# A change to a kernel

A Trainium2 kernel in Tile. Each change is traced through the code before it is run; then its result is given, and at the end why.

## The kernel

This version passes the check below.

~~~python
import math
from contextlib import ExitStack
import concourse.bass as bass
import concourse.tile as tile
from concourse import mybir
from concourse.masks import make_identity
from concourse._compat import with_exitstack
F32 = mybir.dt.float32
F32R = mybir.dt.float32r
BF16 = mybir.dt.bfloat16
I32 = mybir.dt.int32
AF = mybir.ActivationFunctionType
ALU = mybir.AluOpType
PSUM = bass.MemoryType.PSUM
DRAM = bass.MemoryType.DRAM
EPS = 1e-5
HEADS = 8
FAR = 2.0**120
@with_exitstack
def kernel_body(ctx: ExitStack, tc: tile.TileContext, t: dict, out: bass.AP):
    nc = tc.nc
    x, adj, x_turned, adj_turned = t["x"], t["adj"], t["x_turned"], t["adj_turned"]
    B, N, D = x.shape
    P = 128
    NQ = N // P
    ND = D // P
    HD = D // HEADS
    HPC = P // HD
    NG = HEADS // HPC
    DFF = t["L0_gnn_W1"].shape[1]
    NF = DFF // P
    SCALE = 1.0 / math.sqrt(HD)
    const = ctx.enter_context(tc.tile_pool(name="const", bufs=1))
    work = ctx.enter_context(tc.tile_pool(name="work", bufs=2))
    small = ctx.enter_context(tc.tile_pool(name="small", bufs=4))
    ps_s = ctx.enter_context(tc.tile_pool(name="ps_s", bufs=3, space=PSUM))
    ps_t = ctx.enter_context(tc.tile_pool(name="ps_t", bufs=2, space=PSUM))
    ps_a = ctx.enter_context(tc.tile_pool(name="ps_a", bufs=1, space=PSUM))
    ps_l = ctx.enter_context(tc.tile_pool(name="ps_l", bufs=2, space=PSUM))
    dram = ctx.enter_context(tc.tile_pool(name="dram", bufs=4, space=DRAM))
    ctx.enter_context(nc.allow_non_contiguous_dma(reason="biases, once"))
    mask_order = [(0, 0), (1, 0)]
    for b in range(B):
        mask_order += [(b + 2, 0), (b, 1)]
    mask_order = [g for g in mask_order if g[0] < B]
    residual, edges, inputs = {}, {}, {}
    def fetch_input(b):
        if b < B:
            xT = work.tile([P, ND, N], F32, tag="xT0", name=f"xT_{b}_0", bufs=1)
            nc.sync.dma_start(out=xT, in_=x_turned[b].rearrange("(c p) n -> p c n", p=P))
            inputs[b] = xT
    def fetch_residual(b):
        if b < B:
            x_t = work.tile([P, NQ, D], F32, tag="x", name=f"x_{b}", bufs=1)
            nc.sync.dma_start(out=x_t, in_=x[b].rearrange("(c p) d -> p c d", p=P))
            residual[b] = x_t
    def fetch_edges():
        if mask_order:
            b, layer = mask_order.pop(0)
            edges[b, layer] = []
            for i in range(NQ):
                for source in (adj, adj_turned) if layer == 0 else (adj,):
                    a = work.tile([P, N], I32, tag="adj", name=f"adj_{b}_{layer}_{i}", bufs=4)
                    nc.sync.dma_start(out=a, in_=source[b, i * P : (i + 1) * P, :])
                    edges[b, layer].append(a)
    ident = const.tile([P, P], F32, name="ident")
    make_identity(nc, ident)
    others = const.tile([P, P], BF16, name="others")
    nc.vector.tensor_scalar(others, ident, 0.0, None, ALU.is_equal)
    neg_half = const.tile([P, 1], F32, name="neg_half")
    nc.gpsimd.memset(neg_half, -0.5)
    def weight(name):
        w = t[name]
        k, m = w.shape
        w_t = const.tile([P, k // P, m], F32, name=f"w_{name}")
        nc.sync.dma_start(out=w_t, in_=w.rearrange("(c p) m -> p c m", p=P))
        return w_t
    def spread(name, start=0, size=D):
        v = t[name]
        v_t = const.tile([P, size], F32, name=f"s_{name}")
        src = bass.AP(tensor=v.tensor, offset=v.offset + start, ap=[[0, P], [1, size]])
        nc.sync.dma_start(out=v_t, in_=src)
        return v_t
    def column(name, start=0, size=D):
        v_t = const.tile([P, size // P], F32, name=f"c_{name}_{start}")
        nc.sync.dma_start(out=v_t, in_=t[name][start : start + size].rearrange("(c p) -> p c", p=P))
        return v_t
    fetch_input(0)
    wqkv = weight("L0_gnn_Wqkv")
    fetch_edges()
    proj = [
        (
            [wqkv[:, :, i * D : (i + 1) * D] for i in range(3)],
            column("L0_gnn_bqkv", 0),
            column("L0_gnn_bqkv", D),
            spread("L0_gnn_bqkv", 2 * D),
        )
    ]
    wo, bo, ffn, norms = [], [], [], []
    def later_weights():
        wo.append(weight("L0_gnn_Wo"))
        bo.append(spread("L0_gnn_bo"))
        norms.append((spread("L0_gnn_ln1_g"), spread("L0_gnn_ln1_b")))
        norms.append((spread("L0_gnn_ln2_g"), spread("L0_gnn_ln2_b")))
        fetch_residual(0)
        ffn.append((weight("L0_gnn_W1"), column("L0_gnn_b1", 0, DFF)))
        ffn.append((weight("L0_gnn_W2"), spread("L0_gnn_b2")))
        proj.append(
            (
                [weight(f"L1_gnn_W{c}") for c in "qkv"],
                column("L1_gnn_bq"),
                column("L1_gnn_bk"),
                spread("L1_gnn_bv"),
            )
        )
        wo.append(weight("L1_gnn_Wo"))
        bo.append(spread("L1_gnn_bo"))
    turn, share = [0], [3]
    newest = [None]
    def evict_weights(dst, src):
        turn[0] += share[0]
        if turn[0] >= 8:
            turn[0] -= 8
            nc.vector.tensor_copy(dst, src)
        else:
            nc.scalar.copy(dst, src)
    def statistics(y, n):
        st = small.tile([P, 6], F32, tag="st", name=f"st_{n}")
        mv = small.tile([P, 2], F32, tag="mv", name=f"mv_{n}")
        rs = small.tile([P, 1], F32, tag="rs", name=f"rs_{n}")
        nc.vector.bn_stats(st, y)
        nc.vector.bn_aggr(mv, st)
        nc.gpsimd.tensor_scalar(rs, mv[:, 1:2], EPS, None, ALU.add)
        nc.gpsimd.tensor_tensor(rs, rs, neg_half, ALU.pow)
        return mv, rs
    def norm(dst, y, n):
        mv, rs = statistics(y, n)
        nc.vector.tensor_scalar(dst, y, mv[:, 0:1], rs, ALU.subtract, ALU.mult)
    def norm_affine(dst, y, g, b, n):
        mv, rs = statistics(y, n)
        c = small.tile([P, D], F32, tag="cent", name=f"cent_{n}", bufs=2)
        nc.vector.scalar_tensor_tensor(c, y, mv[:, 0:1], g, ALU.subtract, ALU.mult)
        nc.vector.scalar_tensor_tensor(dst, c, rs, b, ALU.mult, ALU.add)
    def plus_row(src, row, n):
        r = small.tile([P, D], F32, tag="xb", name=f"xb_{n}", bufs=2)
        nc.gpsimd.tensor_tensor(r, src, row, ALU.add)
        return r
    def transpose_chunk(dst, src, i, n):
        ps = ps_l.tile([P, ND, P], F32, tag="l", name=f"psT_{n}_{i}")
        for c in range(ND):
            nc.tensor.transpose(ps[:, c, :], src[:, c * P : (c + 1) * P], ident)
        nc.scalar.copy(dst[:, :, i * P : (i + 1) * P], ps)
    def directed_mask(b):
        m = work.tile([P, NQ, N], BF16, tag="m", name=f"m1_{b}", bufs=3)
        for i, a in enumerate(edges.pop((b, 1))):
            nc.vector.tensor_scalar(m[:, i, :], a, 0.0, -FAR, ALU.is_equal, ALU.mult)
        fetch_edges()
        return m
    def symmetric_mask(b):
        m = work.tile([P, NQ, N], BF16, tag="m", name=f"m0_{b}", bufs=3)
        rows = edges.pop((b, 0))
        for i in range(NQ):
            out_of, into = rows[2 * i : 2 * i + 2]
            here = slice(i * P, (i + 1) * P)
            nc.vector.tensor_scalar(m[:, i, :], out_of, 0.0, -FAR, ALU.is_le, ALU.mult)
            nc.vector.scalar_tensor_tensor(m[:, i, :], into, 0.0, m[:, i, :], ALU.is_le, ALU.mult)
            nc.gpsimd.tensor_tensor(m[:, i, here], m[:, i, here], others, ALU.mult)
            yield 0.1
        fetch_edges()
        masks[b] = m
    def queries_keys(xT, layer, n):
        (wq, wk, _), bq, bk, _ = proj[layer]
        halves = []
        for w, bias, name in ((wq, bq, "q"), (wk, bk, "k")):
            d = dram.tile([2, D, N], F32, tag=f"d{name}", name=f"d{name}_{n}")
            halves.append(d)
        for c in range(ND):
            for w, bias, name, d in ((wq, bq, "q", halves[0]), (wk, bk, "k", halves[1])):
                ps = ps_l.tile([P, N], F32, tag="l", name=f"ps{name}_{n}_{c}")
                for i in range(ND):
                    nc.tensor.matmul(
                        ps, w[:, i, c * P : (c + 1) * P], xT[:, i, :], start=(i == 0), stop=(i == ND - 1)
                    )
                y = work.tile([P, N], F32, tag="lo", name=f"lo{name}_{n}_{c}", bufs=3)
                hi = work.tile([P, N], F32R, tag="hi", name=f"hi{name}_{n}_{c}", bufs=3)
                nc.scalar.activation(y, ps, AF.Identity, bias=bias[:, c : c + 1])
                nc.vector.tensor_copy(hi, y)
                nc.gpsimd.tensor_tensor(y, y, hi.bitcast(F32), ALU.subtract)
                nc.sync.dma_start(out=d[0, c * P : (c + 1) * P, :], in_=hi.bitcast(F32))
                nc.sync.dma_start(out=d[1, c * P : (c + 1) * P, :], in_=y)
                yield 1.7
        return halves
    def values(xT, v, i, layer, n):
        wv, bv = proj[layer][0][2], proj[layer][3]
        ps = ps_l.tile([P, 2, D], F32, tag="l", name=f"psV_{n}_{i}")
        for c in range(2):
            for k in range(ND):
                nc.tensor.matmul(
                    ps[:, c, :],
                    xT[:, k, (i + c) * P : (i + c + 1) * P],
                    wv[:, k, :],
                    start=(k == 0),
                    stop=(k == ND - 1),
                )
        nc.vector.tensor_tensor(v[:, i : i + 2, :], ps, bv[:, None, :].to_broadcast([P, 2, D]), ALU.add)
    def attention(dq, dk, v, mask, n):
        total = work.tile([P, NQ, HEADS], F32, tag="sum", name=f"sum_{n}")
        top = work.tile([P, NQ, HEADS], F32, tag="top", name=f"top_{n}")
        cT = []
        for g in range(NG):
            pTs = []
            for j in range(HPC):
                h = g * HPC + j
                here = slice(h * HD, (h + 1) * HD)
                qs = work.tile([P, N], F32R, tag="qs", name=f"qs_{n}_{h}", bufs=3)
                ks = work.tile([P, N], F32R, tag="ks", name=f"ks_{n}_{h}", bufs=3)
                for a in range(2):
                    half = slice(a * 2 * HD, (a + 1) * 2 * HD)
                    nc.sync.dma_start(
                        out=qs[half, :].bitcast(F32),
                        in_=dq[a, here, :][None, :, :].to_broadcast([2, HD, N]),
                    )
                    newest[0] = nc.sync.dma_start(out=ks[half, :].bitcast(F32), in_=dk[:, here, :])
                pT = work.tile([P, NQ, N], F32, tag="pT", name=f"pT_{n}_{h}", bufs=4)
                pTs.append(pT)
                for i in range(NQ):
                    s = ps_s.tile([P, N], F32, tag="s", name=f"psS_{n}_{h}_{i}")
                    nc.tensor.matmul(s, qs[:, i * P : (i + 1) * P], ks, start=True, stop=True)
                    p = work.tile([P, N], F32, tag="p", name=f"p_{n}_{h}_{i}", bufs=5)
                    nc.vector.tensor_tensor_reduce(
                        out=p, in0=s, in1=mask[:, i, :], scale=-SCALE, scalar=3e38,
                        op0=ALU.add, op1=ALU.min, accum_out=top[:, i, h : h + 1],
                    )
                    nc.scalar.activation(
                        p, p, AF.Exp, bias=top[:, i, h : h + 1], scale=-1.0, accum_out=total[:, i, h : h + 1]
                    )
                    ps = ps_t.tile([P, NQ, P], F32, tag="t", name=f"psP_{n}_{h}_{i}")
                    for k in range(NQ):
                        nc.tensor.transpose(ps[:, k, :], p[:, k * P : (k + 1) * P], ident)
                    evict_weights(pT[:, :, i * P : (i + 1) * P], ps)
                    yield 0.66
            acc = ps_a.tile([P, N], F32, tag="a", name=f"psA_{n}_{g}")
            for k in range(NQ):
                for j in range(HPC):
                    h = g * HPC + j
                    nc.tensor.matmul(
                        acc[j * HD : (j + 1) * HD, :],
                        v[:, k, h * HD : (h + 1) * HD],
                        pTs[j][:, k, :],
                        start=(k == 0),
                        stop=(k == NQ - 1),
                    )
            c = work.tile([P, N], F32, tag="cT", name=f"cT_{n}_{g}", bufs=4)
            nc.scalar.copy(c, acc)
            inv = small.tile([P, NQ, HPC], F32, tag="inv", name=f"inv_{n}_{g}", bufs=2)
            nc.vector.reciprocal(inv, total[:, :, g * HPC : (g + 1) * HPC])
            rec = work.tile([P, NQ, HPC, HD], F32, tag="rec", name=f"rec_{n}_{g}", bufs=1)
            nc.gpsimd.tensor_copy(rec, inv[:, :, :, None].to_broadcast([P, NQ, HPC, HD]))
            r = ps_l.tile([P, N], F32, tag="l", name=f"psR_{n}_{g}")
            for i in range(NQ):
                nc.tensor.transpose(r[:, i * P : (i + 1) * P], rec[:, i].rearrange("p h d -> p (h d)"), ident)
            nc.vector.tensor_tensor(c, c, r, ALU.mult)
            cT.append(c)
            yield 4.2
        return cT, top
    def project(cT, i, layer, n):
        ps = ps_l.tile([P, N], F32, tag="l", name=f"psO_{n}_{i}")
        for k in range(NG):
            nc.tensor.matmul(
                ps[:, :D], cT[k][:, i * P : (i + 1) * P], wo[layer][:, k, :], start=(k == 0), stop=(k == NG - 1)
            )
        return ps[:, :D]
    turned, masks, heads, attended, first, second, hidden = {}, {}, {}, {}, {}, {}, {}
    def first_queries(b):
        share[0] = 4
        heads[b] = yield from queries_keys(inputs[b], 0, f"{b}_0")
    def first_values(b):
        xT = inputs.pop(b)
        v = work.tile([P, NQ, D], F32, tag="v", name=f"v_{b}_0", bufs=3)
        for i in range(0, NQ, 2):
            values(xT, v, i, 0, f"{b}_0")
            yield 1.7
        heads[b].append(v)
        fetch_input(b + 1)
    def attend(b, layer):
        q, k, v = heads.pop(b)
        attended[b] = yield from attention(q, k, v, masks.pop(b), f"{b}_{layer}")
    def first_norm(b):
        x_t = residual.pop(b)
        cT, _ = attended.pop(b)
        share[0] = 0
        x1 = work.tile([P, NQ, D], F32, tag="x1", name=f"x1_{b}", bufs=1)
        for i in range(NQ):
            xb = plus_row(x_t[:, i, :], bo[0], f"{b}_0_{i}")
            y = project(cT, i, 0, f"{b}_0")
            r = small.tile([P, D], F32, tag="y", name=f"y_{b}_{i}", bufs=2)
            nc.vector.tensor_tensor(r, y, xb, ALU.add)
            norm_affine(x1[:, i, :], r, *norms[0], f"{b}_1_{i}")
            nc.gpsimd.tensor_tensor(x_t[:, i, :], x_t[:, i, :], norms[1][1], ALU.add)
            yield 0.9
        first[b] = (x_t, x1)
    def expand(b):
        x1 = first[b][1]
        share[0] = 4
        w1, b1 = ffn[0]
        x1T = work.tile([P, ND, N], F32, tag="xT", name=f"xT_{b}_1")
        for i in range(NQ):
            transpose_chunk(x1T, x1[:, i, :], i, f"{b}_1")
        yield 0.9
        hT = work.tile([P, NF, N], F32, tag="hT", name=f"hT_{b}", bufs=1)
        for f in range(NF):
            ps = ps_l.tile([P, N], F32, tag="l", name=f"psH_{b}_{f}")
            for c in range(ND):
                nc.tensor.matmul(
                    ps, w1[:, c, f * P : (f + 1) * P], x1T[:, c, :], start=(c == 0), stop=(c == ND - 1)
                )
            nc.scalar.activation(hT[:, f, :], ps, AF.Relu, bias=b1[:, f : f + 1])
            yield 1.7
        hidden[b] = hT
    def contract(b):
        x_t, x1 = first.pop(b)
        share[0] = 0
        hT = hidden.pop(b)
        w2, b2 = ffn[1]
        x2 = work.tile([P, NQ, D], F32, tag="x2", name=f"x2_{b}")
        x2T = work.tile([P, ND, N], F32, tag="xT", name=f"xT_{b}_2")
        for i in range(NQ):
            ps = ps_l.tile([P, N], F32, tag="l", name=f"psF_{b}_{i}")
            for f in range(NF):
                nc.tensor.matmul(
                    ps[:, :D], hT[:, f, i * P : (i + 1) * P], w2[:, f, :], start=(f == 0), stop=(f == NF - 1)
                )
            x1b = plus_row(x1[:, i, :], b2, f"{b}_1_{i}")
            r = small.tile([P, D], F32, tag="y", name=f"yf_{b}_{i}", bufs=2)
            nc.vector.tensor_tensor(r, ps[:, :D], x1b, ALU.add)
            z = small.tile([P, D], F32, tag="z", name=f"z_{b}_{i}", bufs=2)
            norm_affine(z, r, norms[1][0], x_t[:, i, :], f"{b}_2_{i}")
            norm(x2[:, i, :], z, f"{b}_3_{i}")
            yield 3.4
            if i >= 2:
                transpose_chunk(x2T, x2[:, i - 2, :], i - 2, f"{b}_2")
                yield 0.22
        fetch_residual(b + 1)
        second[b] = x2
        v = work.tile([P, NQ, D], F32, tag="v", name=f"v_{b}_1", bufs=3)
        values(x2T, v, 0, 1, f"{b}_1")
        yield 1.7
        turned[b] = x2T, v
    def second_heads(b):
        masks[b] = directed_mask(b)
        x2 = second[b]
        share[0] = 4
        x2T, v = turned.pop(b)
        for i in range(2, NQ):
            transpose_chunk(x2T, x2[:, i, :], i, f"{b}_2")
        yield 0.45
        heads[b] = yield from queries_keys(x2T, 1, f"{b}_1")
        values(x2T, v, 2, 1, f"{b}_1")
        yield 1.7
        heads[b].append(v)
    def finish(b):
        x2 = second.pop(b)
        cT, top = attended.pop(b)
        share[0] = 0 if b < B - 2 else 4
        for i in range(NQ):
            x2b = plus_row(x2[:, i, :], bo[1], f"{b}_2_{i}")
            y = project(cT, i, 1, f"{b}_1")
            nan = small.tile([P, 1], F32, tag="nan", name=f"nan_{b}_{i}")
            nc.gpsimd.tensor_scalar(nan, top[:, i, 0:1], FAR * SCALE / 2, 3e38, ALU.is_ge, ALU.mult)
            nc.gpsimd.tensor_scalar(nan, nan, 3e38, 0.0, ALU.mult, ALU.mult)
            r = small.tile([P, D], F32, tag="y", name=f"yl_{b}_{i}", bufs=2)
            nc.vector.scalar_tensor_tensor(r, y, nan, x2b, ALU.add, ALU.add)
            o = small.tile([P, D], F32, tag="o", name=f"o_{b}_{i}", bufs=2)
            norm(o, r, f"{b}_4_{i}")
            nc.sync.dma_start(out=out[b, i * P : (i + 1) * P, :], in_=o)
            yield 0.9
    COST = {first_norm: 3.6, expand: 14.5, contract: 15.7, second_heads: 9.0, finish: 3.6, symmetric_mask: 0.4, first_queries: 6.8, first_values: 3.4}
    def piece(f, b, *args):
        return [(COST.get(f, 29.5), f(b, *args))] if 0 <= b < B else []
    def beside(*sides):
        cost = [sum(c for c, _ in side) for side in sides]
        todo = [[g for _, g in side] for side in sides]
        done = [0.0] * len(sides)
        while any(todo):
            k = min((k for k in range(len(sides)) if todo[k]), key=lambda k: done[k] / cost[k])
            try:
                c = next(todo[k][0])
                done[k] += c
                yield c
            except StopIteration:
                todo[k].pop(0)
    def joined(*sides):
        cost = sum(c for side in sides for c, _ in side)
        return [(cost, beside(*[side for side in sides if side]))] if cost else []
    for b in range(-3, B + 1):
        attention_side = piece(attend, b, 1) + piece(attend, b + 2, 0)
        dense_side = (
            piece(first_norm, b + 1)
            + piece(finish, b - 1)
            + joined(piece(expand, b + 1), piece(symmetric_mask, b + 3))
            + piece(contract, b + 1)
            + piece(second_heads, b + 1)
            + piece(first_queries, b + 3)+piece(first_values, b+3)
        )
        for step, _ in enumerate(beside(*[side for side in (attention_side, dense_side) if side])):
            if b == -2 and step == 32:
                with tc.issue_after(newest[0].ins):
                    later_weights()
_WEIGHTS = ["L0_gnn_Wqkv", "L0_gnn_Wo", "L0_gnn_W1", "L0_gnn_W2", "L1_gnn_Wq", "L1_gnn_Wk", "L1_gnn_Wv", "L1_gnn_Wo"]
_INS = [
    "x", "adj", "L0_gnn_bqkv", "L0_gnn_bo", "L0_gnn_ln1_g", "L0_gnn_ln1_b", "L0_gnn_b1", "L0_gnn_b2",
    "L0_gnn_ln2_g", "L0_gnn_ln2_b", "L1_gnn_bq", "L1_gnn_bk", "L1_gnn_bv", "L1_gnn_bo",
]
def kernel(**inputs):
    import numpy as _np
    import concourse.bacc as _bacc
    import concourse.tile as _tile
    from concourse import mybir as _mybir
    from concourse.bass_utils import run_bass_kernel_spmd as _run
    nc = _bacc.Bacc("TRN2", target_bir_lowering=False, num_devices=1)
    arrays, args = {}, {}
    for name in _INS + _WEIGHTS:
        a = _np.asarray(inputs[name])
        a = _np.ascontiguousarray(a.T if name in _WEIGHTS else a)
        arrays[f"in_{name}_dram"] = a
        if name in ("x", "adj"):
            arrays[f"in_{name}_turned_dram"] = _np.ascontiguousarray(a.transpose(0, 2, 1))
    for name, a in arrays.items():
        args[name[3:-5]] = nc.dram_tensor(name, a.shape, _mybir.dt.from_np(a.dtype), kind="ExternalInput").ap()
    out = nc.dram_tensor("out_0_dram", arrays["in_x_dram"].shape, _mybir.dt.float32, kind="ExternalOutput").ap()
    with _tile.TileContext(nc, schedule_with_timeline_sim=True) as tc:
        kernel_body(tc, args, out)
    r = _run(nc, [arrays], core_ids=[0])
    return r.results[0]["out_0_dram"]
~~~

## The check

Each version is built for the chip and then run in the instruction-level simulator with its race detector on. The run must end, and the outputs must be finite and agree with the reference within bounds. A version can fail by a data race, a semaphore race, a deadlock, NaN or inf, wrong values, a read of memory that it has not written, or a refusal by the build. The simulator fills memory that was never written with NaN and refuses most reads of bytes that still belong to an earlier tile. Tile gives a tile its slot at its first write; tiles of one tag take their slots in the order in which the code first writes them, while other ready work may be reordered; a deadlock over slots is found when the kernel is built.

## Change 1, to the kernel above

~~~diff
--- before.py
+++ after.py
@@ -1,5 +1,5 @@
 import math
-from contextlib import ExitStack
+from contextlib import ExitStack, nullcontext
 import concourse.bass as bass
 import concourse.tile as tile
 from concourse import mybir
@@ -116,7 +116,7 @@
         wo.append(weight("L1_gnn_Wo"))
         bo.append(spread("L1_gnn_bo"))
     turn, share = [0], [3]
-    newest = [None]
+    newest = [None, None]
     def evict_weights(dst, src):
         turn[0] += share[0]
         if turn[0] >= 8:
@@ -150,10 +150,13 @@
         for c in range(ND):
             nc.tensor.transpose(ps[:, c, :], src[:, c * P : (c + 1) * P], ident)
         nc.scalar.copy(dst[:, :, i * P : (i + 1) * P], ps)
+    def behind():
+        return tc.issue_after(newest[1].ins) if newest[1] else nullcontext()
     def directed_mask(b):
         m = work.tile([P, NQ, N], BF16, tag="m", name=f"m1_{b}", bufs=3)
         for i, a in enumerate(edges.pop((b, 1))):
-            nc.vector.tensor_scalar(m[:, i, :], a, 0.0, -FAR, ALU.is_equal, ALU.mult)
+            with behind():
+                nc.vector.tensor_scalar(m[:, i, :], a, 0.0, -FAR, ALU.is_equal, ALU.mult)
         fetch_edges()
         return m
     def symmetric_mask(b):
@@ -162,7 +165,8 @@
         for i in range(NQ):
             out_of, into = rows[2 * i : 2 * i + 2]
             here = slice(i * P, (i + 1) * P)
-            nc.vector.tensor_scalar(m[:, i, :], out_of, 0.0, -FAR, ALU.is_le, ALU.mult)
+            with behind():
+                nc.vector.tensor_scalar(m[:, i, :], out_of, 0.0, -FAR, ALU.is_le, ALU.mult)
             nc.vector.scalar_tensor_tensor(m[:, i, :], into, 0.0, m[:, i, :], ALU.is_le, ALU.mult)
             nc.gpsimd.tensor_tensor(m[:, i, here], m[:, i, here], others, ALU.mult)
             yield 0.1
@@ -221,13 +225,13 @@
                         in_=dq[a, here, :][None, :, :].to_broadcast([2, HD, N]),
                     )
                     newest[0] = nc.sync.dma_start(out=ks[half, :].bitcast(F32), in_=dk[:, here, :])
-                pT = work.tile([P, NQ, N], F32, tag="pT", name=f"pT_{n}_{h}", bufs=4)
+                pT = work.tile([P, NQ, N], F32, tag="pT", name=f"pT_{n}_{h}", bufs=5)
                 pTs.append(pT)
                 for i in range(NQ):
                     s = ps_s.tile([P, N], F32, tag="s", name=f"psS_{n}_{h}_{i}")
                     nc.tensor.matmul(s, qs[:, i * P : (i + 1) * P], ks, start=True, stop=True)
-                    p = work.tile([P, N], F32, tag="p", name=f"p_{n}_{h}_{i}", bufs=5)
-                    nc.vector.tensor_tensor_reduce(
+                    p = work.tile([P, N], F32, tag="p", name=f"p_{n}_{h}_{i}", bufs=6)
+                    newest[1] = nc.vector.tensor_tensor_reduce(
                         out=p, in0=s, in1=mask[:, i, :], scale=-SCALE, scalar=3e38,
                         op0=ALU.add, op1=ALU.min, accum_out=top[:, i, h : h + 1],
                     )
@@ -270,7 +274,7 @@
                 ps[:, :D], cT[k][:, i * P : (i + 1) * P], wo[layer][:, k, :], start=(k == 0), stop=(k == NG - 1)
             )
         return ps[:, :D]
-    turned, masks, heads, attended, first, second, hidden = {}, {}, {}, {}, {}, {}, {}
+    turned, masks, heads, attended, first, second = {}, {}, {}, {}, {}, {}
     def first_queries(b):
         share[0] = 4
         heads[b] = yield from queries_keys(inputs[b], 0, f"{b}_0")
@@ -299,36 +303,52 @@
             nc.gpsimd.tensor_tensor(x_t[:, i, :], x_t[:, i, :], norms[1][1], ALU.add)
             yield 0.9
         first[b] = (x_t, x1)
-    def expand(b):
-        x1 = first[b][1]
-        share[0] = 4
+    def transform(b, half):
+        x_t, x1 = first[b]
         w1, b1 = ffn[0]
-        x1T = work.tile([P, ND, N], F32, tag="xT", name=f"xT_{b}_1")
-        for i in range(NQ):
-            transpose_chunk(x1T, x1[:, i, :], i, f"{b}_1")
-        yield 0.9
-        hT = work.tile([P, NF, N], F32, tag="hT", name=f"hT_{b}", bufs=1)
-        for f in range(NF):
-            ps = ps_l.tile([P, N], F32, tag="l", name=f"psH_{b}_{f}")
-            for c in range(ND):
-                nc.tensor.matmul(
-                    ps, w1[:, c, f * P : (f + 1) * P], x1T[:, c, :], start=(c == 0), stop=(c == ND - 1)
-                )
-            nc.scalar.activation(hT[:, f, :], ps, AF.Relu, bias=b1[:, f : f + 1])
+        w2, b2 = ffn[1]
+        H = NQ // 2
+        here = range(half * H, (half + 1) * H)
+        share[0] = 3
+        x1T = work.tile([P, ND, H * P], F32, tag="x1T", name=f"x1T_{b}_{half}", bufs=1)
+        for i in here:
+            transpose_chunk(x1T, x1[:, i, :], i - here[0], f"{b}_1_{half}")
+        yield 0.45
+        hT = work.tile([P, NF, H * P], F32, tag="hT", name=f"hT_{b}_{half}", bufs=1)
+        for f in range(0, NF, 2):
+            ps = ps_l.tile([P, 2, H * P], F32, tag="l", name=f"psH_{b}_{half}_{f}")
+            for k in range(2):
+                for c in range(ND):
+                    nc.tensor.matmul(
+                        ps[:, k, :],
+                        w1[:, c, (f + k) * P : (f + k + 1) * P],
+                        x1T[:, c, :],
+                        start=(c == 0),
+                        stop=(c == ND - 1),
+                    )
+                nc.scalar.activation(hT[:, f + k, :], ps[:, k, :], AF.Relu, bias=b1[:, f + k : f + k + 1])
             yield 1.7
-        hidden[b] = hT
-    def contract(b):
-        x_t, x1 = first.pop(b)
-        share[0] = 0
-        hT = hidden.pop(b)
-        w2, b2 = ffn[1]
-        x2 = work.tile([P, NQ, D], F32, tag="x2", name=f"x2_{b}")
-        x2T = work.tile([P, ND, N], F32, tag="xT", name=f"xT_{b}_2")
-        for i in range(NQ):
+        if half == 0:
+            second[b] = work.tile([P, NQ, D], F32, tag="x2", name=f"x2_{b}")
+            x2T = work.tile([P, ND, N], F32, tag="xT", name=f"xT_{b}_2", bufs=1)
+            v = work.tile([P, NQ, D], F32, tag="v", name=f"v_{b}_1", bufs=3)
+            turned[b] = x2T, v
+        x2 = second[b]
+        x2T, v = turned[b]
+        if half == 1:
+            for i in range(H):
+                transpose_chunk(x2T, x2[:, i, :], i, f"{b}_2")
+            yield 0.45
+        share[0] = 2
+        for i in here:
             ps = ps_l.tile([P, N], F32, tag="l", name=f"psF_{b}_{i}")
             for f in range(NF):
                 nc.tensor.matmul(
-                    ps[:, :D], hT[:, f, i * P : (i + 1) * P], w2[:, f, :], start=(f == 0), stop=(f == NF - 1)
+                    ps[:, :D],
+                    hT[:, f, (i - here[0]) * P : (i - here[0] + 1) * P],
+                    w2[:, f, :],
+                    start=(f == 0),
+                    stop=(f == NF - 1),
                 )
             x1b = plus_row(x1[:, i, :], b2, f"{b}_1_{i}")
             r = small.tile([P, D], F32, tag="y", name=f"yf_{b}_{i}", bufs=2)
@@ -337,15 +357,11 @@
             norm_affine(z, r, norms[1][0], x_t[:, i, :], f"{b}_2_{i}")
             norm(x2[:, i, :], z, f"{b}_3_{i}")
             yield 3.4
-            if i >= 2:
-                transpose_chunk(x2T, x2[:, i - 2, :], i - 2, f"{b}_2")
-                yield 0.22
-        fetch_residual(b + 1)
-        second[b] = x2
-        v = work.tile([P, NQ, D], F32, tag="v", name=f"v_{b}_1", bufs=3)
-        values(x2T, v, 0, 1, f"{b}_1")
-        yield 1.7
-        turned[b] = x2T, v
+        if half == 1:
+            first.pop(b)
+            fetch_residual(b + 1)
+            values(x2T, v, 0, 1, f"{b}_1")
+            yield 1.7
     def second_heads(b):
         masks[b] = directed_mask(b)
         x2 = second[b]
@@ -374,9 +390,9 @@
             norm(o, r, f"{b}_4_{i}")
             nc.sync.dma_start(out=out[b, i * P : (i + 1) * P, :], in_=o)
             yield 0.9
-    COST = {first_norm: 3.6, expand: 14.5, contract: 15.7, second_heads: 9.0, finish: 3.6, symmetric_mask: 0.4, first_queries: 6.8, first_values: 3.4}
+    COST = {first_norm: 3.6, transform: 15.1, second_heads: 9.0, finish: 3.6, symmetric_mask: 0.4, first_queries: 6.8, first_values: 3.4}
     def piece(f, b, *args):
-        return [(COST.get(f, 29.5), f(b, *args))] if 0 <= b < B else []
+        return [(COST.get(f, 30.5), f(b, *args))] if 0 <= b < B else []
     def beside(*sides):
         cost = [sum(c for c, _ in side) for side in sides]
         todo = [[g for _, g in side] for side in sides]
@@ -394,16 +410,10 @@
         return [(cost, beside(*[side for side in sides if side]))] if cost else []
     for b in range(-3, B + 1):
         attention_side = piece(attend, b, 1) + piece(attend, b + 2, 0)
-        dense_side = (
-            piece(first_norm, b + 1)
-            + piece(finish, b - 1)
-            + joined(piece(expand, b + 1), piece(symmetric_mask, b + 3))
-            + piece(contract, b + 1)
-            + piece(second_heads, b + 1)
-            + piece(first_queries, b + 3)+piece(first_values, b+3)
-        )
+        late = lambda f, b: piece(f, b) if b > 1 else []
+        dense_side = piece(symmetric_mask, b+3)+piece(first_queries, b+3)+piece(first_values, b+3) if b < -1 else (piece(first_norm, b + 1)+piece(transform, b + 1, 0)+joined(piece(transform, b + 1, 1), piece(finish, b - 1), piece(symmetric_mask, b + 3))+piece(second_heads, b + 1)+piece(first_queries, b + 3)+piece(first_values, b + 3))
         for step, _ in enumerate(beside(*[side for side in (attention_side, dense_side) if side])):
-            if b == -2 and step == 32:
+            if b == -2 and step == 32 and late:
                 with tc.issue_after(newest[0].ins):
                     later_weights()
 _WEIGHTS = ["L0_gnn_Wqkv", "L0_gnn_Wo", "L0_gnn_W1", "L0_gnn_W2", "L1_gnn_Wq", "L1_gnn_Wk", "L1_gnn_Wv", "L1_gnn_Wo"]
~~~

### Trace

1. The diff in order.
 - Import of `nullcontext`; `newest` gains a second entry.
 - `behind()` wraps the first mask instruction of each row block in `tc.issue_after(newest[1].ins)` (VectorE order only).
 - `pT` goes from bufs 4 to 5, `p` from 5 to 6; `newest[1]` holds the last `tensor_tensor_reduce`.
 - `expand` and `contract` become `transform(b, half)`: tag `x1T` (bufs=1), `hT` halved (bufs=1), `psH` tiles hold two accumulation groups, tag `xT` drops to bufs=1, and `x2` is taken in half 0.
 - The transposes of x2 blocks 0 and 1 move into half 1, before its contraction. `first.pop`, `fetch_residual` and `values` run at the end of half 1.
 - COST and the outer schedule: `finish(b-1)` no longer precedes the feed-forward of `b+1`. It is interleaved with `transform(b+1, 1)`.

2. Shapes. `second_heads` handles `range(2, NQ)` and `values` is called at 0 and 2, so NQ=4 and N=512. `first_norm` costs 3.6 = 4 × 0.9, which agrees. The name gives D=256, hence ND=2, HD=32, HPC=4, NG=2. The old `expand` cost 14.5 = 0.9 + 1.7·NF gives NF=8. B is not printed.

3. Is there room in SBUF? Per partition: `pT` adds 4·512·4 = 8192 bytes and `p` adds 2048. `hT` falls from 8·512·4 = 16384 to 8192, giving back 8192. `xT` falls from 2·4096 to 4096, and `x1T` adds 2·256·4 = 2048, giving back 2048 together. The net is 0 bytes, so space matches the passing version.

4. Is `psH` legal? [128, 2, 256] fp32 is 2048 bytes, one bank. The group k=0 (c=0, 1) ends before k=1 starts. The Trainium skill's PSUM page says `first_mm` clears bits over the bank, not data, so the finished half k=0 keeps its values. ScalarE reading `ps[:, 0, :]` while TensorE writes `ps[:, 1, :]` would touch one bank, but Tile serialises same-bank pairs of two engines within a tensor. This closes.

5. Do the names and indices hold? In half 1, `here` = 2..3, `i - here[0]` = 0..1, and `hT` columns 0..255 exist. `second[b]` and `turned[b]` are set in half 0 and read in half 1. `first.pop(b)` comes after the last `x1` read. `b1[:, f+k:f+k+1]` reaches column 7 of 8. `x1T` and `hT` of half 1 wait for half 0's matmuls, and those do not need x2. This closes.

6. Does `behind()` make a cycle? Each edge runs from an already traced reduce to a mask instruction traced later. That reduce's own mask is earlier in the trace, and its other inputs come from earlier code. No backward edge is visible in the printed lines. `late` is a lambda and therefore truthy, so `later_weights` still fires at b=-2, step 32: attention alone gives 34 steps there.

7. Lifetimes of `x2` (work, bufs=2). Take outer b=1 with B at least 3. `x2_0` was written at outer -1 and its last reader is `finish(0)`, at outer 1. `x2_1` was written at outer 0 and is needed by `finish(1)` at outer 2. `transform(2, 0)` at outer 1 writes `x2_2`. Before the change `finish(0)` stood ahead of `contract(2)`, so `x2_0` could be released first. Now `x2_2`'s first write, `norm(x2[:, i, :], z, ...)` at i=0, precedes `finish(0)` in the code while both slots are held by `x2_0` and `x2_1`. Can `finish(0)` be scheduled around the blocked write?

8. Which instructions of `finish(0)` free `x2_0`? Only the four `plus_row(x2[:, i, :], bo[1], ...)` calls on GpSimd, each writing a tile of tag `xb` (bufs=2). The `xb` tile is released by the following `scalar_tensor_tensor`, which needs `project`'s PSUM tile, tag `l` (bufs=2). The order in which tags `xb` and `l` are written therefore decides.

9. The interleave in `joined`, transform cost 15.1, finish cost 3.6:
 - transform: x1T chunks, done 0.45 (0.030).
 - finish i=0, done 0.9 (0.25).
 - transform f=0 and f=2, done 3.85 (0.255).
 - finish i=1, done 1.8 (0.50).
 - transform f=4 and f=6, done 7.25 (0.480).
 - 0.480 < 0.50, so transform again: `transpose_chunk(x2T, x2[:, i, :], i, ...)` for i=0, 1; done 7.7 (0.510).
 - finish i=2, done 2.7 (0.75).
 - transform contraction i=2, done 11.1 (0.735), still below 0.75, so contraction i=3 follows.
 - finish i=3 comes after that.
 The symmetric mask uses neither tag.

10. Slots while `x2_2` is blocked. In half 0, the i=0 and i=1 tiles of `xb`, `y` and `l` drain, because `r` and `z` can be computed. `z` (2 slots) holds both blocked inputs; `mv` and `rs` (4 slots each) hold two blocked entries. The finish i=0 and i=1 steps need one statistics entry each, and these also drain. So blocks 0 and 1 of `finish(0)` complete, along with every `psH` tile of half 1.

11. The next `l` tile in code order is `psT_2_2_0`. Its first write is the transpose reading `x2_2[:, 0, :]`, which has not been written. Tiles of one tag are first written in code order, so `psO_0_1_2` of finish i=2, and the `psF` tiles of contraction i=2 and i=3, cannot be written before it.

12. Can the remaining two `plus_row` calls still run? The `xb` order after finish i=1 is: finish i=2, contraction i=2, contraction i=3, finish i=3. The first two take the two slots. Finish i=2's tile is held until its `scalar_tensor_tensor` reads `psO`, and contraction i=2's tile until its add reads `psF`; both are tag `l` tiles behind `psT_2_2_0`. Contraction i=3 gets no slot, and finish i=3 stands behind it. So `x2_0[:, 3, :]` is never read and `x2_0` is never released.

13. The cycle is closed: `x2_2` slot → release of `x2_0` → finish i=3 `plus_row` → `xb` slot → the `psO`/`psF` reads → tag `l` order → transpose of `x2_2` → write of `x2_2`. Reordering ready work cannot help, since each link is a slot, a same-tag order or a read of data that is not yet written. It does not hang on exact NF: a smaller NF puts the transposes even earlier.

14. Does it need B ≥ 3? Yes: `finish(b-1)` and `transform(b+1)` coexist only when b-1 ≥ 0 and b+1 < B. B is unseen. The pipeline with `b + 2` and `b + 3`, `share[0] = 0 if b < B - 2 else 4`, and `mask_order` filling two batches ahead all make sense for more than two batches.

15. Ranking. Space, PSUM groups and names closed. The slot cycle over `x2`, `xb` and `l` is met at the build on every schedule once B ≥ 3, before any values can be compared. The forecast is a deadlock found while scheduling; a pass remains only if B ≤ 2.

Verdict before the run: it deadlocks (chance of passing: 6 in 100).

### Result

The version deadlocked.

~~~text
DeadlockException: Deadlock detected!
Tile x_3_4130 (needed by I-4131, InstDMACopy from kernel.py::55) is waiting for a slot of tag 'x' of pool 'work' (bufs=1); all of that tag's slots are held by x_2_2634.
Tile xT_5_0_4562 (needed by I-4563, InstDMACopy from kernel.py::50) is waiting for a slot of tag 'xT0' of pool 'work' (bufs=1); all of that tag's slots are held by xT_4_0_3095.
Tile x2_2_3443 (needed by I-3477, InstTensorScalarPtr from kernel.py::138) is waiting for a slot of tag 'x2' of pool 'work' (bufs=2); all of that tag's slots are held by x2_0_1035, x2_1_2056.
Tile xb_2_1_3_3993 (needed by I-3994, InstTensorTensor from kernel.py::146) is waiting for a slot of tag 'xb' of pool 'small' (bufs=2); all of that tag's slots are held by xb_0_2_2_3836, xb_2_1_2_3899.
Tile nan_1_2_5308 (needed by I-5309, InstTensorScalarPtr from kernel.py::385) is waiting for a slot of tag 'nan' of pool 'small' (bufs=4); all of that tag's slots are held by nan_0_2_3841, nan_0_3_4101, nan_1_0_5082, nan_1_1_5223.
Tile adj_5_0_2_4210 (needed by I-4211, InstDMACopy from kernel.py::64) is waiting for a slot of tag 'adj' of pool 'work' (bufs=4); all of that tag's slots are held by adj_5_0_0_4202, adj_5_0_0_4204, adj_5_0_1_4206, adj_5_0_1_4208.
Tile cT_3_0_0_4177 (needed by I-4178, InstTensorCopy from kernel.py::258) is waiting for a slot of tag 'cT' of pool 'work' (bufs=4); all of that tag's slots are held by cT_0_1_0_2044, cT_0_1_1_2382, cT_1_1_0_3431, cT_1_1_1_3809.
Tile psA_3_0_1_4510 (needed by I-4511, InstMatmult from kernel.py::250) is waiting for a slot of tag 'a' of pool 'ps_a' (bufs=1); all of that tag's slots are held by psA_3_0_0_4160.
Tile rec_3_0_1_4531 (needed by I-4532, InstTensorCopy from kernel.py::262) is waiting for a slot of tag 'rec' of pool 'work' (bufs=1); all of that tag's slots are held by rec_3_0_0_4181.
If the tiles on a line above must be live at the same time, raise bufs= for their tag or give some of them another tag.
[cut]
~~~

## Trying a fix

Steps 9 to 13 found it: `x2_2` waits on `x2_0` and `x2_1` (bufs=2), and `xb_2_1_3` on `xb_0_2_2` and `xb_2_1_2` (bufs=2). The repair must trace `finish` before the transposes of the new `x2`; joining it to half 0 does so without added space.

~~~diff
--- before.py
+++ after.py
@@ -412,5 +412,5 @@
         attention_side = piece(attend, b, 1) + piece(attend, b + 2, 0)
         late = lambda f, b: piece(f, b) if b > 1 else []
-        dense_side = piece(symmetric_mask, b+3)+piece(first_queries, b+3)+piece(first_values, b+3) if b < -1 else (piece(first_norm, b + 1)+piece(transform, b + 1, 0)+joined(piece(transform, b + 1, 1), piece(finish, b - 1), piece(symmetric_mask, b + 3))+piece(second_heads, b + 1)+piece(first_queries, b + 3)+piece(first_values, b + 3))
+        dense_side = piece(symmetric_mask, b+3)+piece(first_queries, b+3)+piece(first_values, b+3) if b < -1 else (piece(first_norm, b + 1)+joined(piece(transform, b + 1, 0), piece(finish, b - 1))+joined(piece(transform, b + 1, 1), piece(symmetric_mask, b + 3))+piece(second_heads, b + 1)+piece(first_queries, b + 3)+piece(first_values, b + 3))
         for step, _ in enumerate(beside(*[side for side in (attention_side, dense_side) if side])):
             if b == -2 and step == 32 and late:
~~~

In half 0 the interleave gives contraction 0, finish 2, contraction 1, finish 3. The two blocked norms fill both `z` slots and two of four `mv` and `rs` slots, yet `xb`, `y` and `l` still drain, so finish 3 reads `x2_0` and frees it. No buffer count grows. The remaining risk is a slot held unexpectedly by reordering, or a fault hidden behind the deadlock; a pass is likely. Chance of passing: 86 in 100.

The patched version passed the check.

The pass confirms that `finish` beside half 0 lets `x2` free its slot, and the patch cures the fault; it was not run on a chip. It moves `finish` from beside half 1 to beside half 0. "The repair must trace `finish`" is too strong: a third `x2` slot would also break the cycle if space allowed. The slot counts of the forecast were not tested alone.

## Why change 1 failed

The rule comes with the check: tiles of one tag are first written in code order, and a new tile waits for a release when all slots of its tag are held. A wait is harmless while the work that frees the slot does not depend on the blocked write, by data or by order, and can still get every slot it needs. Before the change `finish` stood ahead of `contract`, so every read of the old `x2` tile came before the first write of the new one in the code.

On a chip. The build stops while the instructions are being ordered, so no program exists and nothing reaches a chip.

The trace in hindsight. Steps 7 to 13 decided it, and the recount of step 9 holds, as does the zero net space of step 3. Step 14 left B open; the message prints xT_5_0 and adj_5_0, so B is at least 6. Step 13 is too wide where it says that the cycle does not hang on exact NF, for it looks only at a smaller NF. With NF=12 and the same `COST`, finish i=2 would precede the transposes and finish i=3 would precede contraction i=3, so finish i=3 would get an `xb` slot and free `x2_0`. The tag `l` link of step 11 rests on the code and the stated order of first writes, since the printed message has no line for that tag. In the patched version blocks 0 and 1 of the new `x2` still come before finish block 3 in the code, but no transpose of the new `x2` does, so the wait ends.

To carry over. When a change moves the last readers of a tile after the first write of a later tile that needs its slot, check whether those readers can still get every slot they need. Follow each shared tag in code order, including tiles of other steps that wait for the blocked write.
